# A change to a kernel

A Trainium2 kernel in raw Bass. Each change is traced through the code before it is run; then its result is given, and at the end why.

## The inputs

The reference program's inputs, by name, type and shape:

~~~text
x: float32 [4, 256, 256]
itok_BxS_13_99985: int32 [4, 256]
ctx_2048: float32 [4, 256, 256]
L0_ffn_Wg: float32 [8, 256]
L0_ffn_W1: float32 [8, 176, 256]
L0_ffn_W2: float32 [8, 176, 256]
L0_ffn_W3: float32 [8, 256, 176]
~~~

## The kernel

This version passes the check below.

~~~python
from contextlib import ExitStack
import concourse.bass as bass
from concourse import mybir
from concourse.alu_op_type import AluOpType as ALU
F32 = mybir.dt.float32
F32R = mybir.dt.float32r
I32 = mybir.dt.int32
U32 = mybir.dt.uint32
ACT = mybir.ActivationFunctionType
P = 128
TOKENS, D = 1024, 256
TILES = TOKENS // P
HALF_TILES = TILES // 2
HALF = HALF_TILES * P
KD = D // P
VOCAB, EXPERTS1, FF1 = 12500, 4, 256
EXPERTS2, FF2 = 8, 176
CHUNKS = (EXPERTS1 * FF1 // P, EXPERTS2 * FF2 // P)
ROWS = (P // EXPERTS1, P // EXPERTS2)
UPS = (1, 2)
UP_COLS = tuple(n * KD * P for n in UPS)
PIECE = tuple(n + D for n in UP_COLS)
LAG = 2
EPS = 1e-5
RING = 8
WARM = (4, 4)
RSQRT_SEED = 0x5F3759DF - 0x400000 - 2**31
NEWTON_STEPS = 3
PER_EXPERT = VOCAB // EXPERTS1
STEPS = [(b, h, c) for b in range(2) for h in range(2) for c in range(CHUNKS[b])]
FIRST = {(b, h): STEPS.index((b, h, 0)) for b in range(2) for h in range(2)}
LAST = {(b, h): FIRST[b, h] + CHUNKS[b] - 1 for b in range(2) for h in range(2)}
NSTEPS = len(STEPS)
SPLIT_AT = {q: (0, q + 2) for q in range(CHUNKS[0] - 2)}
SPLIT_AT |= {FIRST[0, 1] + 2 * c: (1, c) for c in range(4)}
SPLIT_AT |= {FIRST[1, 0] + c - 4: (1, c) for c in range(4, CHUNKS[1])}
C_IDENT, C_IOTA = 0, P
CONSTS = P + EXPERTS2
def ffn_moe(nc, x, token_ids, weights1, weights2, router, consts, out):
    x_v = x.rearrange("(p t) d -> p t d", t=TILES)
    out_v = out.rearrange("(p t) d -> p t d", t=TILES)
    ctx = ExitStack()
    with ctx:
        def sb(name, shape, dt=F32):
            return ctx.enter_context(nc.sbuf_tensor(name, shape, dt))
        def sem(name):
            return ctx.enter_context(nc.semaphore(name))
        x_sb = sb("x_sb", [P, TILES, D])
        x2_sb = sb("x2_sb", [P, TILES, D])
        norm = sb("norm", [P, HALF_TILES, D])
        out_sb = x_sb
        ids_sb = sb("ids_sb", [P, TILES], I32)
        consts_sb = sb("consts_sb", [P, CONSTS])
        router_raw = sb("router_raw", [P, KD, EXPERTS2])
        router_hl = sb("router_hl", [P, KD, 2, EXPERTS2], F32R)
        raw = sb("raw", [P, RING, PIECE[1]])
        w_hi = (sb("w_hi1", [P, CHUNKS[0], PIECE[0]], F32R), sb("w_hi2", [P, CHUNKS[1], PIECE[1]], F32R))
        w_lo = (sb("w_lo1", [P, CHUNKS[0], PIECE[0]], F32R), sb("w_lo2", [P, CHUNKS[1], PIECE[1]], F32R))
        hT_hi = sb("hT_hi", [P, 2, KD, HALF], F32R)
        hT_lo = sb("hT_lo", [P, 2, KD, HALF], F32R)
        gate = sb("gate", [P, 2, HALF])
        gate_rows = sb("gate_rows", [P, TILES, P])
        silu = sb("silu", [P, 2, HALF])
        gated = sb("gated", [P, 2, HALF])
        act = sb("act", [P, 2, HALF])
        act_hi = sb("act_hi", [P, 2, HALF], F32R)
        act_lo = sb("act_lo", [P, 2, HALF], F32R)
        reached = sb("reached", [P, EXPERTS1 + 1, TILES])
        one_hot = sb("one_hot", [P, EXPERTS1, TILES])
        stats = sb("stats", [P, TILES, 6])
        mv = sb("mv", [P, HALF_TILES, 2])
        var = sb("var", [P, HALF_TILES])
        seed = sb("seed", [P, HALF_TILES], I32)
        rstd = sb("rstd", [P, HALF_TILES])
        newton = sb("newton", [P, HALF_TILES])
        score_part = sb("score_part", [P, HALF_TILES, EXPERTS2])
        score = sb("score", [P, HALF_TILES, EXPERTS2])
        top = sb("top", [P, HALF_TILES, 8])
        top_i = sb("top_i", [P, HALF_TILES, 8], U32)
        gap = sb("gap", [P, HALF_TILES])
        th = sb("th", [P, HALF_TILES])
        prob = sb("prob", [P, 2, HALF_TILES])
        pick = sb("pick", [P, 2, HALF_TILES, EXPERTS2])
        w_tok = sb("w_tok", [P, HALF_TILES, EXPERTS2])
        z = [ctx.enter_context(nc.psum_tensor(f"z{i}", [P, HALF], F32)) for i in range(4)]
        y = [[ctx.enter_context(nc.psum_tensor(f"y{h}{i}", [P, 2 * D], F32)) for i in range(2)] for h in range(2)]
        x_in = [sem(f"x_in{i}") for i in range(TILES // 2)]
        ids_in, consts_in, router_in = sem("ids_in"), sem("consts_in"), sem("router_in")
        w_in = [[sem(f"w_in{b}_{c}") for c in range(CHUNKS[b])] for b in range(2)]
        w_hi_done, w_lo_pool, w_lo_vector = sem("w_hi_done"), sem("w_lo_pool"), sem("w_lo_vector")
        router_split = sem("router_split")
        pool_chain, dve_chain = sem("pool_chain"), sem("dve_chain")
        gate_rows_done = sem("gate_rows_done")
        gate_T, gate_done = sem("gate_T"), sem("gate_done")
        norm_done, norm_T, hT_hi_done, hT_lo_done = sem("norm_done"), sem("norm_T"), sem("hT_hi_done"), sem("hT_lo_done")
        scored, gap_done, th_done = sem("scored"), sem("gap_done"), sem("th_done")
        up_done, silu_done, gated_done, act_done = sem("up_done"), sem("silu_done"), sem("gated_done"), sem("act_done")
        act_hi_done, act_lo_done, down_done = sem("act_hi_done"), sem("act_lo_done"), sem("down_done")
        y_read, out_ready, stored = sem("y_read"), sem("out_ready"), sem("stored")
        block = ctx.enter_context(nc.Block())
        ident = consts_sb[:, C_IDENT:C_IDENT + P]
        iota = consts_sb[:, C_IOTA:C_IOTA + EXPERTS2]
        def piece_no(b, c):
            return b * CHUNKS[0] + c + 1
        def lo_by_vector(b, c):
            return b == 0 and c % 2 == 1
        def wait_lo(engine, b, c):
            if lo_by_vector(b, c):
                engine.wait_ge(w_lo_vector, c // 2 + 1)
            elif b == 0:
                engine.wait_ge(w_lo_pool, c // 2 + 1)
            else:
                engine.wait_ge(w_lo_pool, CHUNKS[0] // 2 + c + 1)
        def raw_piece(b, c):
            return raw[:, (piece_no(b, c) - 1) % RING, 0:PIECE[b]]
        def ln_no(b, h):
            return 2 * b + h
        def gate_bank(b, h):
            return y[1][h] if b == 0 else y[h][0]
        def tiles_of(h):
            return range(h * HALF_TILES, (h + 1) * HALF_TILES)
        @block.sync
        def _(sp):
            def load_piece(b, c):
                if piece_no(b, c) > RING:
                    n = piece_no(b, c) - RING - 1
                    wait_lo(sp, *((0, n) if n < CHUNKS[0] else (1, n - CHUNKS[0])))
                sp.dma_start(raw_piece(b, c), (weights1, weights2)[b][:, c, :]).then_inc(w_in[b][c], 16)
            def load_x(i):
                sp.dma_start(x_sb[:, 2 * i:2 * i + 2, :], x_v[:, 2 * i:2 * i + 2, :]).then_inc(x_in[i], 16)
            load_x(0)
            load_x(1)
            sp.dma_start(consts_sb[:], consts).then_inc(consts_in, 16)
            sp.dma_start(ids_sb[:], token_ids).then_inc(ids_in, 16)
            for c in range(3):
                load_piece(0, c)
            load_x(2)
            load_x(3)
            for c in range(3, CHUNKS[0]):
                load_piece(0, c)
            sp.dma_start(router_raw[:], router).then_inc(router_in, 16)
            for c in range(CHUNKS[1]):
                load_piece(1, c)
            for n in range(4):
                sp.wait_ge(out_ready, n + 1)
                sp.dma_start(out_v[:, 2 * n:2 * n + 2, :], out_sb[:, 2 * n:2 * n + 2, :]).then_inc(stored, 16)
            sp.wait_ge(stored, 64)
        @block.gpsimd
        def _(pool):
            def weight_lo(b, c):
                pool.wait_ge(w_hi_done, piece_no(b, c))
                nc.gpsimd.tensor_tensor(w_lo[b][:, c, :], raw_piece(b, c), w_hi[b][:, c, :].bitcast(F32),
                                        ALU.subtract).then_inc(w_lo_pool, 1)
            nc.gpsimd.memset(reached[:, 0, :], 1.0).then_inc(pool_chain, 1)
            nc.gpsimd.memset(reached[:, EXPERTS1, :], 0.0).then_inc(pool_chain, 1)
            pool.wait_ge(ids_in, 16)
            for e in range(1, EXPERTS1):
                nc.gpsimd.tensor_scalar(reached[:, e, :], ids_sb[:], float(e * PER_EXPERT), None, ALU.is_ge)\
                    .then_inc(pool_chain, 1)
            pool.wait_ge(pool_chain, EXPERTS1 + 1)
            nc.gpsimd.tensor_tensor(one_hot[:], reached[:, 0:EXPERTS1, :], reached[:, 1:, :], ALU.subtract)\
                .then_inc(pool_chain, 1)
            weight_lo(0, 0)
            pool.wait_ge(pool_chain, EXPERTS1 + 2)
            for h in range(2):
                t0 = h * HALF_TILES
                rows = gate_rows[:, t0:t0 + HALF_TILES, :].rearrange("p t (e r) -> p t e r", r=ROWS[0])
                picks = one_hot[:, :, t0:t0 + HALF_TILES].rearrange("p e t -> p t e").unsqueeze(3)
                nc.gpsimd.tensor_copy(rows, picks.to_broadcast([P, HALF_TILES, EXPERTS1, ROWS[0]]))\
                    .then_inc(gate_rows_done, 1)
            for q, (b, h, c) in enumerate(STEPS):
                if b == 0:
                    pool.wait_ge(silu_done, q + 1)
                    if q >= 2:
                        pool.wait_ge(act_done, q - 1)
                    if c == 0:
                        pool.wait_ge(gate_done, ln_no(b, h) + 1)
                    nc.gpsimd.tensor_tensor(gated[:, q % 2, :], silu[:, q % 2, :], gate[:, h, :], ALU.mult)\
                        .then_inc(gated_done, 1)
                if q in SPLIT_AT and not lo_by_vector(*SPLIT_AT[q]):
                    weight_lo(*SPLIT_AT[q])
        @block.scalar
        def _(act_e):
            def weight_hi(b, c):
                act_e.wait_ge(w_in[b][c], 16)
                nc.scalar.copy(w_hi[b][:, c, :], raw_piece(b, c)).then_inc(w_hi_done, 1)
            def tokens_hi(b, h):
                for k in range(KD):
                    act_e.wait_ge(norm_T, KD * ln_no(b, h) + k + 1)
                    if b == 1 and k == 0:
                        act_e.wait_ge(up_done, LAST[0, h] + 1)
                    nc.scalar.copy(hT_hi[:, h, k, :], y[h][k][:]).then_inc(hT_hi_done, 1)
            def gates_out(b, h):
                act_e.wait_ge(gate_T, ln_no(b, h) + 1)
                if b == 1:
                    act_e.wait_ge(gated_done, LAST[0, h] + 1)
                nc.scalar.copy(gate[:, h, :], gate_bank(b, h)[:]).then_inc(gate_done, 1)
            def round_act(q):
                act_e.wait_ge(act_done, q + 1)
                if q >= 2:
                    act_e.wait_ge(down_done, q - 1)
                nc.scalar.copy(act_hi[:, q % 2, :], act[:, q % 2, :]).then_inc(act_hi_done, 1)
            nc.scalar.preload_act_table(ACT.Silu)
            weight_hi(0, 0)
            weight_hi(0, 1)
            tokens_hi(0, 0)
            gates_out(0, 0)
            gates_out(0, 1)
            for q, (b, h, c) in enumerate(STEPS):
                act_e.wait_ge(up_done, q + 1)
                if q >= 2:
                    act_e.wait_ge(act_done, q - 1)
                nc.scalar.activation(silu[:, q % 2, :], z[2 * (q % 2)][:], ACT.Silu).then_inc(silu_done, 1)
                if q >= 1:
                    round_act(q - 1)
                if (b, h, c) == (0, 0, 3):
                    act_e.wait_ge(router_in, 16)
                    nc.scalar.copy(router_hl[:, :, 0, :], router_raw[:]).then_inc(router_split, 1)
                if (b, h, c) == (0, 0, 4):
                    tokens_hi(0, 1)
                for hh in range(2):
                    q0 = LAST[0, hh] + 1
                    if q == q0 + 5:
                        tokens_hi(1, hh)
                    if q == q0 + 6:
                        act_e.wait_ge(gap_done, hh + 1)
                        nc.scalar.activation(th[:], gap[:], ACT.Tanh, scale=0.5).then_inc(th_done, 1)
                    if q == q0 + 8:
                        gates_out(1, hh)
                if q in SPLIT_AT:
                    weight_hi(*SPLIT_AT[q])
            round_act(NSTEPS - 1)
        @block.vector
        def _(dve):
            chain = [0]
            def link(ins):
                chain[0] += 1
                ins.then_inc(dve_chain, 1)
                dve.wait_ge(dve_chain, chain[0])
            def statistics(h, src):
                tiles = tiles_of(h)
                for t in tiles:
                    if src is x_sb and t % 2 == 0:
                        dve.wait_ge(x_in[t // 2], 16)
                    last = nc.vector.bn_stats(stats[:, t, :], src[:, t, :])
                link(last)
                for i, t in enumerate(tiles):
                    last = nc.vector.bn_aggr(mv[:, i, :], stats[:, t, :])
                link(last)
            def inverse_deviation():
                link(nc.vector.tensor_scalar(var[:], mv[:, :, 1], EPS, 0.5, ALU.add, ALU.mult))
                link(nc.vector.tensor_scalar(seed[:], var[:].bitcast(I32), 1, None, ALU.logical_shift_right))
                link(nc.vector.tensor_scalar(rstd[:].bitcast(I32), seed[:], -1.0, float(RSQRT_SEED), ALU.mult, ALU.add))
                for _ in range(NEWTON_STEPS):
                    link(nc.vector.tensor_tensor(newton[:], rstd[:], rstd[:], ALU.mult))
                    link(nc.vector.tensor_tensor(newton[:], newton[:], var[:], ALU.mult))
                    link(nc.vector.scalar_tensor_tensor(rstd[:], newton[:], 1.5, rstd[:], ALU.subtract, ALU.mult))
            def normalise(b, h, src):
                if ln_no(b, h):
                    dve.wait_ge(norm_T, KD * ln_no(b, h))
                for i, t in enumerate(tiles_of(h)):
                    nc.vector.tensor_scalar(norm[:, i, :], src[:, t, :], mv[:, i, 0:1], rstd[:, i:i + 1],
                                            ALU.subtract, ALU.mult).then_inc(norm_done, 1)
            def tokens_lo(b, h):
                for k in range(KD):
                    dve.wait_ge(hT_hi_done, KD * ln_no(b, h) + k + 1)
                    nc.vector.tensor_tensor(hT_lo[:, h, k, :], y[h][k][:], hT_hi[:, h, k, :].bitcast(F32),
                                            ALU.subtract).then_inc(hT_lo_done, 1)
            def add_block(b, h, src, dst, done):
                dve.wait_ge(down_done, LAST[b, h] + 1)
                for i in range(2):
                    t = h * HALF_TILES + 2 * i
                    ins = nc.vector.tensor_tensor(dst[:, t:t + 2, :].rearrange("p t d -> p (t d)"), y[h][i][:],
                                                  src[:, t:t + 2, :].rearrange("p t d -> p (t d)"), ALU.add)
                    ins.then_inc(done, 1)
            def best_two(h):
                dve.wait_ge(scored, h + 1)
                sc = y[h][0][:, 0:HALF_TILES * 2 * EXPERTS2].rearrange("p (t a e) -> p t a e", a=2, e=EXPERTS2)
                link(nc.vector.tensor_copy(score_part[:], sc[:, :, 1, :]))
                link(nc.vector.tensor_tensor(score[:], sc[:, :, 0, :], score_part[:], ALU.add))
                for i in range(HALF_TILES):
                    last = nc.vector.max(top[:, i, :], score[:, i, :])
                link(last)
                for i in range(HALF_TILES):
                    last = nc.vector.max_index(top_i[:, i, :], top[:, i, :], score[:, i, :])
                link(last)
                nc.vector.tensor_tensor(gap[:], top[:, :, 1], top[:, :, 0], ALU.subtract).then_inc(gap_done, 1)
                for j in range(2):
                    last = nc.vector.tensor_tensor(
                        pick[:, j, :, :], iota.unsqueeze(1).to_broadcast([P, HALF_TILES, EXPERTS2]),
                        top_i[:, :, j:j + 1].to_broadcast([P, HALF_TILES, EXPERTS2]), ALU.is_equal)
                link(last)
            def softmax_gates(h):
                dve.wait_ge(th_done, h + 1)
                for j, s in enumerate((-0.5, 0.5)):
                    last = nc.vector.tensor_scalar(prob[:, j, :], th[:], s, 0.5, ALU.mult, ALU.add)
                link(last)
                for j in range(2):
                    last = nc.vector.tensor_tensor(
                        pick[:, j, :, :], pick[:, j, :, :],
                        prob[:, j, :].unsqueeze(2).to_broadcast([P, HALF_TILES, EXPERTS2]), ALU.mult)
                link(last)
                link(nc.vector.tensor_tensor(w_tok[:], pick[:, 0, :, :], pick[:, 1, :, :], ALU.add))
                for i, t in enumerate(tiles_of(h)):
                    nc.vector.tensor_copy(gate_rows[:, t, :].rearrange("p (e r) -> p e r", r=ROWS[1]),
                                          w_tok[:, i, :].unsqueeze(2).to_broadcast([P, EXPERTS2, ROWS[1]]))\
                        .then_inc(gate_rows_done, 1)
            def act_low(q):
                dve.wait_ge(act_hi_done, q + 1)
                if q >= 2:
                    dve.wait_ge(down_done, q - 1)
                nc.vector.tensor_tensor(act_lo[:, q % 2, :], act[:, q % 2, :], act_hi[:, q % 2, :].bitcast(F32),
                                        ALU.subtract).then_inc(act_lo_done, 1)
            def weight_lo(b, c):
                dve.wait_ge(w_hi_done, piece_no(b, c))
                nc.vector.tensor_tensor(w_lo[b][:, c, :], raw_piece(b, c), w_hi[b][:, c, :].bitcast(F32),
                                        ALU.subtract).then_inc(w_lo_vector, 1)
            statistics(0, x_sb)
            inverse_deviation()
            normalise(0, 0, x_sb)
            tokens_lo(0, 0)
            weight_lo(0, 1)
            for q, (b, h, c) in enumerate(STEPS):
                if b == 1:
                    dve.wait_ge(up_done, q + 1)
                    if c == 0:
                        dve.wait_ge(gate_done, ln_no(b, h) + 1)
                    nc.vector.tensor_tensor(gated[:, q % 2, :], gate[:, h, :], z[2 * (q % 2) + 1][:], ALU.mult)\
                        .then_inc(gated_done, 1)
                if q >= 1:
                    act_low(q - 1)
                dve.wait_ge(gated_done, q + 1)
                if b == 0:
                    nc.vector.tensor_tensor(act[:, q % 2, :], gated[:, q % 2, :], z[2 * (q % 2)][:], ALU.mult)\
                        .then_inc(act_done, 1)
                else:
                    dve.wait_ge(silu_done, q + 1)
                    nc.vector.tensor_tensor(act[:, q % 2, :], gated[:, q % 2, :], silu[:, q % 2, :], ALU.mult)\
                        .then_inc(act_done, 1)
                if q in SPLIT_AT and lo_by_vector(*SPLIT_AT[q]):
                    weight_lo(*SPLIT_AT[q])
                if q == 3:
                    dve.wait_ge(router_split, 1)
                    nc.vector.tensor_tensor(router_hl[:, :, 1, :], router_raw[:], router_hl[:, :, 0, :].bitcast(F32),
                                            ALU.subtract).then_inc(router_split, 1)
                if q == 1:
                    statistics(1, x_sb)
                if q == 2:
                    inverse_deviation()
                if q == 3:
                    normalise(0, 1, x_sb)
                if q == 4:
                    tokens_lo(0, 1)
                for hh in range(2):
                    q0 = LAST[0, hh] + 1
                    if q == q0 + 2:
                        add_block(0, hh, x_sb, x2_sb, y_read)
                    if q == q0 + 3:
                        dve.wait_ge(y_read, 2 * hh + 2)
                        statistics(hh, x2_sb)
                    if q == q0 + 4:
                        inverse_deviation()
                        normalise(1, hh, x2_sb)
                    if q == q0 + 5:
                        tokens_lo(1, hh)
                    if q == q0 + 6:
                        best_two(hh)
                    if q == q0 + 7:
                        softmax_gates(hh)
                if q == LAST[1, 0] + 3:
                    add_block(1, 0, x2_sb, out_sb, out_ready)
            act_low(NSTEPS - 1)
            add_block(1, 1, x2_sb, out_sb, out_ready)
        @block.tensor
        def _(pe):
            def transpose_gates(b, h, bank):
                for i, t in enumerate(tiles_of(h)):
                    pe.wait_ge(gate_rows_done, h + 1 if b == 0 else 2 + t + 1)
                    last = nc.tensor.transpose(bank[:, i * P:(i + 1) * P], gate_rows[:, t, :], ident)
                last.then_inc(gate_T, 1)
            def transpose_tokens(b, h):
                for k in range(KD):
                    for i in range(HALF_TILES):
                        pe.wait_ge(norm_done, HALF_TILES * ln_no(b, h) + i + 1)
                        last = nc.tensor.transpose(y[h][k][:, i * P:(i + 1) * P], norm[:, i, k * P:(k + 1) * P], ident)
                    last.then_inc(norm_T, 1)
            def route_scores(h):
                pe.wait_ge(hT_lo_done, KD * ln_no(1, h) + KD)
                pe.wait_ge(router_split, 2)
                for i in range(HALF_TILES):
                    cols = slice(i * P, (i + 1) * P)
                    o = y[h][0][:, i * 2 * EXPERTS2:(i + 1) * 2 * EXPERTS2]
                    for j, k in enumerate((0, 1)):
                        if k == KD - 1:
                            for kk in range(KD):
                                nc.tensor.matmul(o[:, 0:EXPERTS2], hT_lo[:, h, kk, cols], router_hl[:, kk, 0, :],
                                                 start=False, stop=False)
                        last = nc.tensor.matmul(o, hT_hi[:, h, k, cols],
                                                router_hl[:, k, :, :].rearrange("p a e -> p (a e)"),
                                                start=(k == 0), stop=(k == KD - 1))
                last.then_inc(scored, 1)
            def up(q):
                b, h, c = STEPS[q]
                wait_lo(pe, b, c)
                if c == 0:
                    pe.wait_ge(hT_lo_done, KD * ln_no(b, h) + KD)
                if q >= 2:
                    pe.wait_ge(act_done, q - 1)
                for m in range(UPS[b]):
                    bank = z[2 * (q % 2) + m]
                    for k in range(KD):
                        cols = slice((m * KD + k) * P, (m * KD + k + 1) * P)
                        nc.tensor.matmul(bank[:], w_lo[b][:, c, cols], hT_hi[:, h, k, :], start=(k == 0), stop=False)
                        nc.tensor.matmul(bank[:], w_hi[b][:, c, cols], hT_lo[:, h, k, :], start=False, stop=False)
                        last = nc.tensor.matmul(bank[:], w_hi[b][:, c, cols], hT_hi[:, h, k, :], start=False,
                                                stop=(k == KD - 1))
                last.then_inc(up_done, 1)
            def down(q):
                b, h, c = STEPS[q]
                pe.wait_ge(act_lo_done, q + 1)
                wd = slice(UP_COLS[b], PIECE[b])
                for i in range(HALF_TILES):
                    rows = slice(i * P, (i + 1) * P)
                    o = y[h][i // 2][:, (i % 2) * D:(i % 2 + 1) * D]
                    first = c == 0 and i % 2 == 0
                    for j, (a, w) in enumerate(((act_lo, w_hi), (act_hi, w_lo), (act_hi, w_hi))):
                        last = nc.tensor.matmul(o, a[:, q % 2, rows], w[b][:, c, wd], start=(first and j == 0),
                                                stop=(c == CHUNKS[b] - 1 and j == 2), skip_group_check=True)
                last.then_inc(down_done, 1)
            def warm(n):
                pe.wait_ge(w_hi_done, 1)
                for _ in range(n):
                    nc.tensor.matmul(z[3][:], w_hi[0][:, 0, 0:P], w_hi[0][:, 0, 0:HALF], start=True, stop=True)
            pe.wait_ge(consts_in, 16)
            warm(WARM[0])
            transpose_tokens(0, 0)
            warm(WARM[1])
            transpose_gates(0, 0, gate_bank(0, 0))
            for q in range(NSTEPS + LAG):
                if q < NSTEPS:
                    up(q)
                if q == 0:
                    transpose_gates(0, 1, gate_bank(0, 1))
                if q == 4:
                    pe.wait_ge(gate_done, 2)
                    transpose_tokens(0, 1)
                for hh in range(2):
                    q0 = LAST[0, hh] + 1
                    if q == q0 + 5:
                        pe.wait_ge(y_read, 2 * hh + 2)
                        transpose_tokens(1, hh)
                    if q == q0 + 6:
                        route_scores(hh)
                    if q == q0 + 8:
                        transpose_gates(1, hh, gate_bank(1, hh))
                if q >= LAG:
                    b, h, c = STEPS[q - LAG]
                    if c == 0:
                        if b == 0:
                            pe.wait_ge(hT_lo_done, KD * ln_no(0, h) + KD)
                        else:
                            pe.wait_ge(gate_done, ln_no(1, h) + 1)
                    down(q - LAG)
def kernel(x, itok_BxS_13_99985, ctx_2048, L0_ffn_Wg, L0_ffn_W1, L0_ffn_W2, L0_ffn_W3):
    import numpy as np
    import concourse.bacc as bacc
    from concourse.bass_utils import run_bass_kernel_spmd
    c1, c2 = CHUNKS
    ctx = np.asarray(ctx_2048)
    up1 = ctx.reshape(EXPERTS1, c1, ROWS[0], KD, P).transpose(4, 1, 3, 0, 2).reshape(P, c1, KD * P)
    down1 = ctx.reshape(EXPERTS1, D, c1, ROWS[0]).transpose(0, 3, 2, 1).reshape(P, c1, D)
    ups2 = [np.asarray(w).reshape(EXPERTS2, c2, ROWS[1], KD, P).transpose(4, 1, 3, 0, 2).reshape(P, c2, KD * P)
            for w in (L0_ffn_W1, L0_ffn_W2)]
    down2 = np.asarray(L0_ffn_W3).reshape(EXPERTS2, D, c2, ROWS[1]).transpose(0, 3, 2, 1).reshape(P, c2, D)
    consts = np.zeros((P, CONSTS), np.float32)
    consts[:, C_IDENT:C_IDENT + P] = np.eye(P)
    consts[:, C_IOTA:] = np.arange(EXPERTS2)
    arrays = {
        "x_dram": np.ascontiguousarray(np.asarray(x).reshape(TOKENS, D)),
        "token_ids_dram": np.ascontiguousarray(np.asarray(itok_BxS_13_99985).reshape(P, TILES)),
        "weights1_dram": np.ascontiguousarray(np.concatenate([up1, down1], axis=2)),
        "weights2_dram": np.ascontiguousarray(np.concatenate([*ups2, down2], axis=2)),
        "router_dram": np.ascontiguousarray(np.asarray(L0_ffn_Wg).reshape(EXPERTS2, KD, P).transpose(2, 1, 0)),
        "consts_dram": consts,
    }
    nc = bacc.Bacc("TRN2", target_bir_lowering=False, num_devices=1)
    ins = [nc.dram_tensor(n, a.shape, mybir.dt.from_np(a.dtype), kind="ExternalInput").ap() for n, a in arrays.items()]
    out = nc.dram_tensor("out_dram", (TOKENS, D), F32, kind="ExternalOutput").ap()
    ffn_moe(nc, *ins, out)
    r = run_bass_kernel_spmd(nc, [arrays], core_ids=[0])
    return r.results[0]["out_dram"].reshape(np.asarray(x).shape)
~~~

## The check

Each version is built for the chip and then run in the instruction-level simulator with its race detector on. The run must end, and the outputs must be finite and agree with the reference within bounds. A version can fail by a data race, a semaphore race, a deadlock, NaN or inf, wrong values, a read of memory that it has not written, or a refusal by the build. The simulator fills memory that was never written with NaN and refuses most reads of bytes that still belong to an earlier tile.

## Change 1, to the kernel above

~~~diff
--- before.py
+++ after.py
@@ -72,7 +72,7 @@
         var = sb("var", [P, HALF_TILES])
         seed = sb("seed", [P, HALF_TILES], I32)
         rstd = sb("rstd", [P, HALF_TILES])
-        newton = sb("newton", [P, HALF_TILES])
+        half_neg = sb("half_neg", [P, HALF_TILES])
         score_part = sb("score_part", [P, HALF_TILES, EXPERTS2])
         score = sb("score", [P, HALF_TILES, EXPERTS2])
         top = sb("top", [P, HALF_TILES, 8])
@@ -96,6 +96,7 @@
         scored, gap_done, th_done = sem("scored"), sem("gap_done"), sem("th_done")
         up_done, silu_done, gated_done, act_done = sem("up_done"), sem("silu_done"), sem("gated_done"), sem("act_done")
         act_hi_done, act_lo_done, down_done = sem("act_hi_done"), sem("act_lo_done"), sem("down_done")
+        var_done, rstd_done = sem("var_done"), sem("rstd_done")
         y_read, out_ready, stored = sem("y_read"), sem("out_ready"), sem("stored")
         block = ctx.enter_context(nc.Block())
         ident = consts_sb[:, C_IDENT:C_IDENT + P]
@@ -151,23 +152,28 @@
                 pool.wait_ge(w_hi_done, piece_no(b, c))
                 nc.gpsimd.tensor_tensor(w_lo[b][:, c, :], raw_piece(b, c), w_hi[b][:, c, :].bitcast(F32),
                                         ALU.subtract).then_inc(w_lo_pool, 1)
+            def inverse_deviation(b, h):
+                pool.wait_ge(var_done, ln_no(b, h) + 1)
+                nc.gpsimd.tensor_tensor(rstd[:], var[:], half_neg[:], ALU.pow).then_inc(rstd_done, 1)
+            nc.gpsimd.memset(half_neg[:], -0.5).then_inc(pool_chain, 1)
             nc.gpsimd.memset(reached[:, 0, :], 1.0).then_inc(pool_chain, 1)
             nc.gpsimd.memset(reached[:, EXPERTS1, :], 0.0).then_inc(pool_chain, 1)
             pool.wait_ge(ids_in, 16)
             for e in range(1, EXPERTS1):
                 nc.gpsimd.tensor_scalar(reached[:, e, :], ids_sb[:], float(e * PER_EXPERT), None, ALU.is_ge)\
                     .then_inc(pool_chain, 1)
-            pool.wait_ge(pool_chain, EXPERTS1 + 1)
+            pool.wait_ge(pool_chain, EXPERTS1 + 2)
             nc.gpsimd.tensor_tensor(one_hot[:], reached[:, 0:EXPERTS1, :], reached[:, 1:, :], ALU.subtract)\
                 .then_inc(pool_chain, 1)
             weight_lo(0, 0)
-            pool.wait_ge(pool_chain, EXPERTS1 + 2)
+            pool.wait_ge(pool_chain, EXPERTS1 + 3)
             for h in range(2):
                 t0 = h * HALF_TILES
                 rows = gate_rows[:, t0:t0 + HALF_TILES, :].rearrange("p t (e r) -> p t e r", r=ROWS[0])
                 picks = one_hot[:, :, t0:t0 + HALF_TILES].rearrange("p e t -> p t e").unsqueeze(3)
                 nc.gpsimd.tensor_copy(rows, picks.to_broadcast([P, HALF_TILES, EXPERTS1, ROWS[0]]))\
                     .then_inc(gate_rows_done, 1)
+            inverse_deviation(0, 0)
             for q, (b, h, c) in enumerate(STEPS):
                 if b == 0:
                     pool.wait_ge(silu_done, q + 1)
@@ -177,6 +183,12 @@
                         pool.wait_ge(gate_done, ln_no(b, h) + 1)
                     nc.gpsimd.tensor_tensor(gated[:, q % 2, :], silu[:, q % 2, :], gate[:, h, :], ALU.mult)\
                         .then_inc(gated_done, 1)
+                if q == 2:
+                    inverse_deviation(0, 1)
+                for hh in range(2):
+                    q0 = LAST[0, hh] + 1
+                    if q == q0 + 4:
+                        inverse_deviation(1, hh)
                 if q in SPLIT_AT and not lo_by_vector(*SPLIT_AT[q]):
                     weight_lo(*SPLIT_AT[q])
         @block.scalar
@@ -248,14 +260,9 @@
                     last = nc.vector.bn_aggr(mv[:, i, :], stats[:, t, :])
                 link(last)
             def inverse_deviation():
-                link(nc.vector.tensor_scalar(var[:], mv[:, :, 1], EPS, 0.5, ALU.add, ALU.mult))
-                link(nc.vector.tensor_scalar(seed[:], var[:].bitcast(I32), 1, None, ALU.logical_shift_right))
-                link(nc.vector.tensor_scalar(rstd[:].bitcast(I32), seed[:], -1.0, float(RSQRT_SEED), ALU.mult, ALU.add))
-                for _ in range(NEWTON_STEPS):
-                    link(nc.vector.tensor_tensor(newton[:], rstd[:], rstd[:], ALU.mult))
-                    link(nc.vector.tensor_tensor(newton[:], newton[:], var[:], ALU.mult))
-                    link(nc.vector.scalar_tensor_tensor(rstd[:], newton[:], 1.5, rstd[:], ALU.subtract, ALU.mult))
+                nc.vector.tensor_scalar(var[:], mv[:, :, 1], EPS, None, ALU.add).then_inc(var_done, 1)
             def normalise(b, h, src):
+                dve.wait_ge(rstd_done, ln_no(b, h) + 1)
                 if ln_no(b, h):
                     dve.wait_ge(norm_T, KD * ln_no(b, h))
                 for i, t in enumerate(tiles_of(h)):
~~~

### Trace

1. Hunks in order.
 - `newton` [P, HALF_TILES] becomes `half_neg`, same shape (128 x 4 fp32).
 - Semaphores `var_done` and `rstd_done` are added.
 - On GpSimd: a helper `inverse_deviation(b, h)` that writes `rstd` from `var` and `half_neg` by `ALU.pow`; a memset of `half_neg` that increments `pool_chain`; two `pool_chain` thresholds up by one; a call for (0,0) before the step loop.
 - In the GpSimd loop: a call for (0,1) at q == 2 and for (1,hh) at q == q0 + 4.
 - On VectorE: `inverse_deviation()` shrinks to one `var` write with `var_done`; the seed, the Newton loop and their links go.
 - `normalise` starts with a wait on `rstd_done`.

2. Constants. CHUNKS = (1024/128, 1408/128) = (8, 11). STEPS: (0,0) is q 0..7, (0,1) is 8..15, (1,0) is 16..26, (1,1) is 27..37. q0 is 8 for hh = 0 and 16 for hh = 1, so the GpSimd calls fall at q = 12 and q = 20. `ln_no` gives 0, 1, 2, 3.

3. Names and buffers. Does any line still use `newton`? Its only three uses were in the removed loop. `seed` stays allocated and unused, and `NEWTON_STEPS` stays as an unused constant. The SBUF size is unchanged, because one [P, 4] buffer replaces another.

4. `pool_chain` arithmetic. Increments before `one_hot` are 1 (`half_neg`) + 2 (`reached` ends) + 3 (e = 1, 2, 3) = 6, and the wait asks for EXPERTS1 + 2 = 6. The subtract then makes 7, and the next wait asks for EXPERTS1 + 3 = 7. Each wait needs every increment issued so far, so no partial set can satisfy it. `half_neg` is complete when the 6 is met, long before the first pow; the same-engine read after write that the Trainium skill warns about on GpSimd is therefore covered by a semaphore.

5. Operand legality. `nc.gpsimd.tensor_tensor(rstd[:], var[:], half_neg[:], ALU.pow)` has three [128, 4] fp32 operands, all in SBUF, so the ban on GpSimd touching PSUM is not met. Each starts at partition 0. The Trainium skill does not say which ALU operations GpSimd takes in this form; it describes its body as a software loop on the cores. No printed line refuses pow, but this remains the one point of legality that is not settled by text. The `var` write uses `EPS, None, ALU.add`, a one-operation tensor_scalar like the printed shift with `1, None`.

6. Arithmetic. The old code held 0.5 * (variance + EPS) and ran y * (0.5 * v * y * y - 1.5) from a negative seed; three sign flips gave a positive 1/sqrt(variance + EPS). The new `var` is variance + EPS without the 0.5, and its power -0.5 is the same positive quantity. The variance is nonnegative and EPS is 1e-5, so the base is positive and no NaN arises. The half factor was dropped together with the Newton form, so the scale agrees.

7. First trip. VectorE: `statistics(0, x_sb)` links the aggregates, so `mv` is complete. The `var` write then increments `var_done` to 1, and `normalise(0,0)` waits for `rstd_done` >= 1. GpSimd reaches its call after `weight_lo(0, 0)`, which waits `w_hi_done` >= 1, and after the two `gate_rows` copies, which need `ids_in`. `w_hi_done` comes from ScalarE's first `weight_hi`, which waits only on a load. Could ScalarE be stuck in `tokens_hi(0,0)` first? Both `weight_hi(0,0)` and `weight_hi(0,1)` precede it. The sync queue's first 8 pieces need no ring wait. No cycle exists here, and `rstd` is written before it is read.

8. Second trip, (0,1). At q = 2 VectorE waits `gated_done` >= 3, writes `act`, then writes `var` (`var_done` = 2). GpSimd issues its gated product for q = 2 first and only then waits for `var_done` >= 2. Would VectorE need anything later from GpSimd to reach that write? `act_low(1)` needs ScalarE's rounding of step 1, issued after silu(2), which needs `up(2)`; `up(2)` needs `w_lo` (0,2), made by GpSimd at q = 0. That is already past. At q = 3 VectorE waits `gated_done` >= 4, which GpSimd issues after the pow and `weight_lo(0, 4)`; the latter waits on ScalarE's `weight_hi(0, 4)`, issued at its own q = 2. Both proceed.

9. Reuse hazards at that trip. Does VectorE overwrite `var` while GpSimd still reads it for (0,0)? `normalise(0,0)` waited for `rstd_done` >= 1, the completion of that read, and the second `var` write is later in VectorE's queue. Does GpSimd overwrite `rstd` while `normalise(0,0)` reads it? The pow waits for `var_done` >= 2, signalled by an instruction behind four normalise operations. Beyond queue position there is a chain: those four raise `norm_done`, TensorE transposes after them, ScalarE copies, and `tokens_lo(0,0)` waits `hT_hi_done` before VectorE reaches q = 2. The reads are therefore complete.

10. `mv` after the removed links. `normalise` reads `mv` and `rstd` as scalars. `mv` was linked in `statistics`, and `rstd` now has the `rstd_done` wait in place of the final link. The next `statistics(1, x_sb)` at q = 1 rewrites `mv`, but the `norm_done` → `hT_hi_done` chain of step 9 completed the old reads. The `var` operation's own read of `mv` is complete once `rstd_done` is met.

11. Third trip, q = 12. GpSimd finishes its gated product, then waits `var_done` >= 3. VectorE at q = 12 consumes `gated_done` >= 13, writes `act`, then runs `inverse_deviation()` and `normalise(1, 0)` in the same step. The `x2_sb` statistics come at q = 11 after `add_block` at q = 10, whose `down_done` >= 8 is met by TensorE's `down(7)` in iteration 9. GpSimd's q = 10 and 11 products are already issued. Its `weight_lo(1, 2)` sits behind the pow but is not needed by TensorE until `up(18)`. No cycle closes.

12. Last trip, q = 20, is the tightest, because GpSimd makes all the block-2 `w_lo` pieces. Before the call it has issued `weight_lo(1, 4..7)` at q = 16..19. VectorE at q = 20 needs `up(20)`, which uses chunk 4, and silu(20). `weight_lo(1, 8)`, held behind the wait, serves `up(24)`. ScalarE performs `weight_hi(1, 7)` at q = 19, before `tokens_hi(1, 1)` at q = 21. Piece 16's load waits for `w_lo` (0,7), made by VectorE at q = 5. `add_block(0, 1)` at q = 18 needs `down(15)` in TensorE iteration 17. GpSimd's wait therefore always ends.
 The buffer rules repeat: `rstd_done` >= 3 guards `var`, and `var_done` >= 4 follows the readers of the third `rstd`, whose `norm_done` chain has also been consumed.

13. Semaphore uniqueness. Only VectorE increments `var_done`, and the next increment follows a wait on `rstd_done`; only GpSimd increments `rstd_done`. The two ping-pong, so thresholds 1..4 each have one meaning, and neither is cleared.

14. Weighing. The riskiest new access is GpSimd's rewrite of the shared `rstd`; it closes on `pool.wait_ge(var_done, ln_no(b, h) + 1)` behind the completed normalise reads. The q = 20 wait closes because `up(20)` needs only chunk 4. The remaining doubt is whether the build accepts pow on GpSimd. The forecast is that the version passes.

Verdict before the run: it passes the check (chance of passing: 88 in 100).

### Result

The version passed the check.

## Why change 1 passed

A near version deadlocked:

~~~text
DeadlockException: Deadlock detected!
simulate(): machine quiescent with 8 timeline(s) still parked — deadlock:
  Core 0: DVE waits for PL, PL waits for DVE.
  Core 0: DVE is stuck at I-546 (TensorTensor, kernel.py:341): gated_done (Sem144) is 2 and must be >= 3. PL I-127 (TensorTensor, kernel.py:190) would add 1, but comes 2 instructions after I-124, where PL is stuck; 35 more instructions would add to it.
  Core 0: PL is stuck at I-124 (TensorTensor, kernel.py:157): var_done (Sem149) is 1 and must be >= 2. DVE I-547 (TensorScalarPtr, kernel.py:263) would add 1, but comes 1 instruction after I-546, where DVE is stuck; 2 more instructions would add to it.
[cut]
~~~

From that version to this one:

~~~diff
--- before.py
+++ after.py
@@ -176,10 +176,4 @@
             inverse_deviation(0, 0)
             for q, (b, h, c) in enumerate(STEPS):
-                if q == 2:
-                    inverse_deviation(0, 1)
-                for hh in range(2):
-                    q0 = LAST[0, hh] + 1
-                    if q == q0 + 4:
-                        inverse_deviation(1, hh)
                 if b == 0:
                     pool.wait_ge(silu_done, q + 1)
@@ -190,4 +184,10 @@
                     nc.gpsimd.tensor_tensor(gated[:, q % 2, :], silu[:, q % 2, :], gate[:, h, :], ALU.mult)\
                         .then_inc(gated_done, 1)
+                if q == 2:
+                    inverse_deviation(0, 1)
+                for hh in range(2):
+                    q0 = LAST[0, hh] + 1
+                    if q == q0 + 4:
+                        inverse_deviation(1, hh)
                 if q in SPLIT_AT and not lo_by_vector(*SPLIT_AT[q]):
                     weight_lo(*SPLIT_AT[q])
~~~

The fragile place is the second `rstd` hand-off, at q = 2. VectorE reaches its `var` write only after `dve.wait_ge(gated_done, q + 1)`, which is `gated_done` >= 3 there. GpSimd must therefore issue its third `gated` product before it blocks on `pool.wait_ge(var_done, ln_no(b, h) + 1)`, which is `var_done` >= 2. In this version the line `if q == 2:` stands after the product's `.then_inc(gated_done, 1)`, so the product is already issued.

The near version put the call above `if b == 0:`. Its message names the pair: DVE stuck at I-546 with `gated_done` at 2, needing 3; PL stuck at I-124 with `var_done` at 1, needing 2. Each missing increment lies behind the other engine's blocked instruction.

The same order matters at q = 12, where block 1 still takes its products from GpSimd; the near version stopped before that, so it was not run. At q = 20 GpSimd makes no product. VectorE then needs `up(20)`, which uses chunk 4, whose `w_lo` was issued at q = 16.

Data reuse also holds. `normalise` waits on `rstd_done`, and the `norm_done`, `norm_T`, `hT_hi_done` chain finishes the old `rstd` reads before the next `var_done`. The deciding rule, an in-order queue blocked at a wait, comes from the code and the message.

The trace in hindsight. The forecast was right. Step 8 decided it: GpSimd "issues its gated product for q = 2 first and only then waits for `var_done` >= 2", the very order the near version reverses. Steps 11 and 12 carried the same test to q = 12 and q = 20, and their chunk and step numbers recount correctly. Step 5 left open whether GpSimd takes `ALU.pow`; the pass settles that for this build and simulator, while a chip was not run. No step rested on left-out lines.

To carry over. When a computation moves to another engine inside a step loop, check at each call that the helper engine issues every increment the producer needs to reach its signal before it waits for that signal. Position within the same trip can decide between progress and a two-engine cycle.
